# Shortening the last image's tail: a precombined centring-and-projection weight, an accumulated centring product, a moved FFN weight product and a reordered end of the PE and Vector programs

A Trainium2 kernel in raw Bass, reviewed for correctness before it was run.

## The reference

~~~python
import numpy as np
import jax
import jax.numpy as jnp
def _softmax(x, axis=-1):
    return jax.nn.softmax(x, axis=axis)
def _gelu(x):
    return jax.nn.gelu(x, approximate=True)
def _silu(x):
    return jax.nn.silu(x)
def _sigmoid(x):
    return jax.nn.sigmoid(x)
def _layernorm(x, axis=-1, eps=1e-05):
    m = jnp.mean(x, axis=axis, keepdims=True)
    v = jnp.var(x, axis=axis, keepdims=True)
    return (x - m) / jnp.sqrt(v + eps)
def _scatter_add(tgt, idx, src, axis=0):
    return tgt.at[idx].add(src)
def _segment_sum(src, seg, n):
    return jax.ops.segment_sum(src, seg, n)
kernel_name = 'mk_metaformer_d1_conv_nchw512_r4_11ce72'
def setup_inputs(seed: int=0):
    np.random.seed(seed)
    _w = jnp.asarray
    def _rec_inputs():
        import jax
        import jax.numpy as jnp
        _gk = jax.random.key(seed)
        x = 7.22e-05 + 1 * jax.random.normal(jax.random.fold_in(_gk, 1), (4, 128, 16, 16), jnp.float32)
        return x
    x = _rec_inputs()
    def _L0_conv_setup():
        import jax, jax.numpy as jnp
        import numpy as np
        N_HEADS = 8
        EPS = 1e-05
        key = jax.random.key(seed)
        ks = jax.random.split(key, 5)
        B, C, H, W = (4, 128, 16, 16)
        X = jax.random.normal(ks[0], (B, C, H, W), dtype=jnp.float32)
        gamma = jnp.ones((C,), dtype=jnp.float32)
        beta = jnp.zeros((C,), dtype=jnp.float32)
        Wqkv = jax.random.normal(ks[1], (3 * C, C), dtype=jnp.float32) * 0.02
        bqkv = jnp.zeros((3 * C,), dtype=jnp.float32)
        Wproj = jax.random.normal(ks[2], (C, C), dtype=jnp.float32) * 0.02
        bproj = jnp.zeros((C,), dtype=jnp.float32)
        return {'X': X, 'gamma': gamma, 'beta': beta, 'Wqkv': Wqkv, 'bqkv': bqkv, 'Wproj': Wproj, 'bproj': bproj}
    _L0_conv_all = _L0_conv_setup()
    _L0_conv_in = {k: v for k, v in _L0_conv_all.items() if k in ('gamma', 'beta', 'Wqkv', 'bqkv', 'Wproj', 'bproj')}
    del _L0_conv_all
    def _L0_ffn_setup():
        import jax, jax.numpy as jnp
        import numpy as np
        BLOCK = 16
        NF4_TABLE = jnp.array([-1.0, -0.6961928009986877, -0.5250730514526367, -0.39491748809814453, -0.28444138169288635, -0.18477343022823334, -0.09105003625154495, 0.0, 0.07958029955625534, 0.16093020141124725, 0.24611230194568634, 0.33791524171829224, 0.44070982933044434, 0.5626170039176941, 0.7229568362236023, 1.0], dtype=jnp.float32)
        def _dequant_nf4(qidx, scales):
            w = NF4_TABLE[qidx].reshape(-1, BLOCK) * scales[:, None]
            return w.reshape(qidx.shape)
        key = jax.random.key(seed)
        k1, k2, k3, k4 = jax.random.split(key, 4)
        x = jax.random.normal(k1, (4, 2048, 128), dtype=jnp.float32)
        qidx = jax.random.randint(k2, (128, 128), 0, 16, dtype=jnp.int32)
        scales = jax.random.uniform(k3, (1024,), dtype=jnp.float32)
        W = jax.random.normal(k4, (128, 128), dtype=jnp.float32) * (1.0 / np.sqrt(512.0))
        return {'x': x, 'qidx': qidx, 'scales': scales, 'W': W}
    _L0_ffn_all = _L0_ffn_setup()
    _L0_ffn_in = {k: v for k, v in _L0_ffn_all.items() if k in ('qidx', 'scales', 'W')}
    del _L0_ffn_all
    return {'x': x, 'L0_conv_gamma': _L0_conv_in['gamma'], 'L0_conv_beta': _L0_conv_in['beta'], 'L0_conv_Wqkv': _L0_conv_in['Wqkv'], 'L0_conv_bqkv': _L0_conv_in['bqkv'], 'L0_conv_Wproj': _L0_conv_in['Wproj'], 'L0_conv_bproj': _L0_conv_in['bproj'], 'L0_ffn_qidx': _L0_ffn_in['qidx'], 'L0_ffn_scales': _L0_ffn_in['scales'], 'L0_ffn_W': _L0_ffn_in['W']}
def reference(x, L0_conv_gamma, L0_conv_beta, L0_conv_Wqkv, L0_conv_bqkv, L0_conv_Wproj, L0_conv_bproj, L0_ffn_qidx, L0_ffn_scales, L0_ffn_W):
    import jax
    import jax.numpy as jnp
    def _L0_conv_ref(X, gamma, beta, Wqkv, bqkv, Wproj, bproj):
        import jax, jax.numpy as jnp
        import numpy as np
        N_HEADS = 8
        EPS = 1e-05
        B, C, H, W = X.shape
        hw = H * W
        d3 = 3 * C // N_HEADS
        scale = jnp.sqrt(jnp.asarray(C / N_HEADS, dtype=X.dtype))
        t = X.reshape(B, C, hw).transpose(0, 2, 1)
        mu = jnp.mean(t, axis=-1, keepdims=True)
        var = jnp.var(t, axis=-1, keepdims=True)
        t = (t - mu) * jax.lax.rsqrt(var + EPS) * gamma + beta
        t = t @ Wqkv.T + bqkv
        t = t.reshape(B, hw, N_HEADS, d3).transpose(0, 2, 1, 3)
        Q, K, V = jnp.split(t, 3, axis=-1)
        S = jnp.einsum('bhqd,bhkd->bhqk', Q, K) / scale
        A = jax.nn.softmax(S, axis=-1)
        O = jnp.einsum('bhqk,bhkd->bhqd', A, V)
        O = O.transpose(0, 2, 1, 3).reshape(B, hw, C)
        O = O @ Wproj.T + bproj
        return O.transpose(0, 2, 1).reshape(B, C, H, W)
    def _L0_ffn_ref(x, qidx, scales, W):
        import jax, jax.numpy as jnp
        import numpy as np
        BLOCK = 16
        NF4_TABLE = jnp.array([-1.0, -0.6961928009986877, -0.5250730514526367, -0.39491748809814453, -0.28444138169288635, -0.18477343022823334, -0.09105003625154495, 0.0, 0.07958029955625534, 0.16093020141124725, 0.24611230194568634, 0.33791524171829224, 0.44070982933044434, 0.5626170039176941, 0.7229568362236023, 1.0], dtype=jnp.float32)
        def _dequant_nf4(qidx, scales):
            w = NF4_TABLE[qidx].reshape(-1, BLOCK) * scales[:, None]
            return w.reshape(qidx.shape)
        w_lora = _dequant_nf4(qidx, scales)
        y = jnp.einsum('bsd,od->bso', x, w_lora)
        out = jnp.einsum('bsd,od->bso', y, W)
        return out
    def _gn(v, G=32, eps=1e-05):
        B_, C_, H_, W_ = v.shape
        g = v.reshape(B_, G, C_ // G, H_, W_)
        m = jnp.mean(g, axis=(2, 3, 4), keepdims=True)
        s = jnp.var(g, axis=(2, 3, 4), keepdims=True)
        return ((g - m) / jnp.sqrt(s + eps)).reshape(v.shape)
    def _ln_c(v, eps=1e-06):
        m = jnp.mean(v, axis=1, keepdims=True)
        s = jnp.var(v, axis=1, keepdims=True)
        return (v - m) / jnp.sqrt(s + eps)
    def _ln_t(v, eps=1e-05):
        m = jnp.mean(v, axis=-1, keepdims=True)
        s = jnp.var(v, axis=-1, keepdims=True)
        return (v - m) / jnp.sqrt(s + eps)
    def _to_tokens(v):
        B_, C_, H_, W_ = v.shape
        return v.reshape(B_, C_, H_ * W_).transpose(0, 2, 1)
    def _from_tokens(t, like):
        B_, C_, H_, W_ = like.shape
        return t.transpose(0, 2, 1).reshape(B_, C_, H_, W_)
    x = x + _L0_conv_ref(_ln_c(x), L0_conv_gamma, L0_conv_beta, L0_conv_Wqkv, L0_conv_bqkv, L0_conv_Wproj, L0_conv_bproj)
    t = _to_tokens(x)
    t = t + _L0_ffn_ref(_ln_t(t), L0_ffn_qidx, L0_ffn_scales, L0_ffn_W)
    x = _from_tokens(t, x)
    return x
_drawn_inputs = setup_inputs
def setup_inputs(seed=0):
    import zlib
    import numpy as np
    out = dict(_drawn_inputs(seed))
    spreads = {'L0_conv_gamma': (1.0, 0.6),
     'L0_conv_beta': (0.0, 0.8),
     'L0_conv_bqkv': (0.0, 0.304),
     'L0_conv_bproj': (0.0, 0.1)}
    factors = {'L0_conv_Wqkv': 8.0}
    for name, (base, spread) in spreads.items():
        noise = np.random.default_rng([zlib.crc32(name.encode()), seed]).standard_normal(out[name].shape)
        drawn = base * np.exp(spread * noise) if base else spread * noise
        out[name] = jnp.asarray(drawn.astype(out[name].dtype))
    for name, factor in factors.items():
        out[name] = (out[name] * factor).astype(out[name].dtype)
    return out
~~~

## The kernel before

This version passed the check below.

~~~python
from contextlib import ExitStack
import concourse.bass as bass
from concourse import mybir
ALU = mybir.AluOpType
ACT = mybir.ActivationFunctionType
AX_X = mybir.AxisListType.X
F32 = mybir.dt.float32
I32 = mybir.dt.int32
NF4 = [-1.0, -0.6961928009986877, -0.5250730514526367, -0.39491748809814453, -0.28444138169288635,
       -0.18477343022823334, -0.09105003625154495, 0.0, 0.07958029955625534, 0.16093020141124725,
       0.24611230194568634, 0.33791524171829224, 0.44070982933044434, 0.5626170039176941,
       0.7229568362236023, 1.0]
NF4_BLOCK = 16
EPS_CHANNEL = 1e-6
EPS_ATTN = 1e-5
EPS_FFN = 1e-5
def metaformer_kernel(nc, x, gamma, beta, wqkv, bqkv, wproj, bproj, qidx, scales, wffn, out):
    B, C, HH, WW = x.shape
    T = HH * WW
    NH = 8
    D = C // NH
    P = 128
    NT = T // P
    GH = 4
    R = P // GH
    NG = NH // GH
    NGRP = B * NG
    NB = B * NH
    NJ = T // R
    NE = 12
    L = B - 1
    assert C == P and NT == 2 and D == 16 and T == 256 and R == 2 * D and B == 4
    MROW = (D, 0)
    x_v = x.rearrange("b c h w -> b c (h w)")
    out_v = out.rearrange("b c h w -> b c (h w)")
    col = lambda v: v.rearrange("(c a) -> c a", a=1)
    with ExitStack() as ctx:
        def sb(name, shape, dt=F32):
            return ctx.enter_context(nc.sbuf_tensor(name, shape, dt))
        def pb(name, shape):
            return ctx.enter_context(nc.psum_tensor(name, shape, F32))
        def sem(name):
            return ctx.enter_context(nc.semaphore(name))
        xs = sb("xs", [P, B, T])
        xb = sb("xb", [P, B, T])
        ident, cmat, avg = sb("ident", [P, P]), sb("cmat", [P, P]), sb("avg", [P, P])
        gcol, bcol, bpcol = sb("gcol", [P, 1]), sb("bcol", [P, 1]), sb("bpcol", [P, 1])
        braw, bsum = sb("braw", [P, 3]), sb("bsum", [P, 3])
        mask, ones = sb("mask", [P, NG]), sb("ones", [P, NG])
        bpv = sb("bpv", [P, 1])
        Q, K, V = range(3)
        bqk = sb("bqk", [P, 2, NG])
        wqkv_n = sb("wqkv_n", [P, 3, C])
        wproj_n, wffn_n = sb("wproj_n", [P, C]), sb("wffn_n", [P, C])
        wqk_t = sb("wqk_t", [P, 2, C])
        wv_t = sb("wv_t", [P, C])
        wx_t = sb("wx_t", [P, 2, C])
        wproj_t, wffn_t = wx_t[:, 0, :], wx_t[:, 1, :]
        qidx_i, qidx_f = sb("qidx_i", [P, C], I32), sb("qidx_f", [P, C])
        scale_s = sb("scale_s", [P, C // NF4_BLOCK])
        pick = sb("pick", [P, len(NF4), C])
        lora_s = sb("lora_s", [P, C // NF4_BLOCK, NF4_BLOCK])
        lora_m, lora_c = sb("lora_m", [P, 2]), sb("lora_c", [P, C])
        w2c_t = sb("w2c_t", [P, C])
        eps1, eps2 = sb("eps1", [P, 1]), sb("eps2", [P, 1])
        sq1, ln1v, rs1 = sb("sq1", [P, B, T]), sb("ln1v", [P, B, T]), sb("rs1", [P, B, T])
        tc = sb("tc", [P, B, T])
        qt = sb("qt", [P, B, NG, T])
        kt = sb("kt", [P, B, NG, T])
        vp = sb("vp", [P, B, NT, NH, R])
        mx = sb("mx", [P, NB, NT])
        ex = sb("ex", [P, NE, NT, T])
        ob = sb("ob", [P, B, NG, NJ, R])
        rden = sb("rden", [P, B, NJ, NG])
        on = sb("on", [P, B, NJ, NG, D])
        ot = sb("ot", [P, B, T])
        x1c = sb("x1c", [P, B, T])
        sq2, ln2v, rs2 = sb("sq2", [P, B, T]), sb("ln2v", [P, B, T]), sb("rs2", [P, B, T])
        fr = sb("fr", [P, B, T])
        res = sb("res", [P, B, T])
        S0, S1, S2, E0, E1, OB, MA, MB = (pb(n, [P, 2 * T]) for n in ("S0", "S1", "S2", "E0", "E1", "OB", "MA", "MB"))
        x_in = [sem(f"x_in{b}") for b in range(B)]
        wqkv_in, affine_in, braw_in = sem("wqkv_in"), sem("affine_in"), sem("braw_in")
        wproj_in, wffn_in, nf4_in, bproj_in = sem("wproj_in"), sem("wffn_in"), sem("nf4_in"), sem("bproj_in")
        fill_ok, ident_ok, cmat_ok, eps_ok = sem("fill_ok"), sem("ident_ok"), sem("cmat_ok"), sem("eps_ok")
        vones_ok, mask_ok, bsum_ok, bqk_ok = sem("vones_ok"), sem("mask_ok"), sem("bsum_ok"), sem("bqk_ok")
        pe_bb, pe_bpv, bpv_ok, xb_ok = sem("pe_bb"), sem("pe_bpv"), sem("bpv_ok"), sem("xb_ok")
        nf4_step, lora_ok = sem("nf4_step"), sem("lora_ok")
        pe_w, wqk_ok, wv_ok, pe_wx, wx_ok = (sem(n) for n in ("pe_w", "wqk_ok", "wv_ok", "pe_wx", "wx_ok"))
        lora_step, pe_w2c, w2c_ok = sem("lora_step"), sem("pe_w2c"), sem("w2c_ok")
        pe_c1, sq1_ok, pe_v1, ln1_ok, rs1_ok, tc_ok = (
            sem(n) for n in ("pe_c1", "sq1_ok", "pe_v1", "ln1_ok", "rs1_ok", "tc_ok"))
        pe_k, pe_q, k_ok, k1_ok, q_ok, pe_v, v_ok = (
            sem(n) for n in ("pe_k", "pe_q", "k_ok", "k1_ok", "q_ok", "pe_v", "v_ok"))
        pe_max, max_ok = sem("pe_max"), sem("max_ok")
        m_in = [sem(f"m_in{g}") for g in range(NGRP)]
        pe_s, ex_ok, pe_av, ob_ok = sem("pe_s"), sem("ex_ok"), sem("pe_av"), sem("ob_ok")
        rden_ok, on_ok, ot_ok = sem("rden_ok"), sem("on_ok"), sem("ot_ok")
        pe_x1, x1_ok, pe_c2, sq2_ok, pe_v2, ln2_ok, rs2_ok = (
            sem(n) for n in ("pe_x1", "x1_ok", "pe_c2", "sq2_ok", "pe_v2", "ln2_ok", "rs2_ok"))
        pe_f, fr_ok, res_ok, stored = (sem(n) for n in ("pe_f", "fr_ok", "res_ok", "stored"))
        (last_ex, last_av, last_ob, last_rden, last_on, last_ot, last_c2, last_sq, last_v2, last_ln, last_rs,
         last_x1, last_x1c, last_f, last_fr, last_res) = (sem("last_" + n) for n in (
             "ex", "av", "ob", "rden", "on", "ot", "c2", "sq", "v2", "ln", "rs", "x1", "x1c", "f", "fr", "res"))
        UNITS = (NB - 2 * GH) // 2
        FIRST_LATE = NB - 2 * GH
        def max_heads(u):
            return (2 * GH + 2 * u, 2 * GH + 2 * u + 1)
        def exp_heads(u):
            g, r = divmod(u, 2)
            return (GH * g + 2, GH * g + 3) if r == 0 else (GH * g, GH * g + 1)
        EXP_ORDER = [v for u in range(UNITS) for v in exp_heads(u)] + list(range(FIRST_LATE, NB))
        EXP_AT = {v: n for n, v in enumerate(EXP_ORDER)}
        def max_bank(v):
            return (S0, S1, S2, OB)[v % GH] if v < 2 * GH else (S0, S1, S2)[(v - 2 * GH) % 3]
        def max_before(v):
            return v - GH if v < 2 * GH + 3 else v - 3
        def exp_bank(n):
            return (E0, E1)[n % 2] if n < FIRST_LATE else (S0, E0, E1, S1, S2, S0, E0, E1)[n - FIRST_LATE]
        CENTER1, VAR1 = (None, None, None, 0), (None, None, None, 1)
        KQ, VAL = (None, None, 1, 3), (None, 3, 5, 9)
        DIVIDE, PROJ = (4, 8), (5, 9)
        CENTER2, VAR2, GATE = (7, 10), (9, 11), (11,)
        W2C = 5
        LATE_G, LATE_B = NGRP - 3, L - 1
        def av_at(u):
            g, r = divmod(u - 2, 2)
            return g if r == 0 and 0 <= g < LATE_G else None
        def due(units, u):
            return units.index(u) if u in units else None
        def front(b):
            return (E0, E1, E0, OB)[b]
        LA, LX, LG = (S1, E0), (OB, S2), (S0, E1)
        def qv_bank(b):
            return OB if b == L else MA
        def x1_bank(b):
            return S1 if b == LATE_B else MB
        block = ctx.enter_context(nc.Block())
        @block.sync
        def _(sp):
            sp.dma_start(xs[:, 0, :], x_v[0]).then_inc(x_in[0], 16)
            sp.dma_start(wqkv_n[:, :, :], wqkv.rearrange("(a p) c -> p a c", p=P)).then_inc(wqkv_in, 16)
            sp.dma_start(xs[:, 1, :], x_v[1]).then_inc(x_in[1], 16)
            with nc.allow_non_contiguous_dma(reason="small vectors, one element per partition"):
                for part in (Q, K, V):
                    sp.dma_start(braw[:, part:part + 1],
                                 bqkv.rearrange("(h p d a) -> p h d a", h=NH, p=3, a=1)[part]).then_inc(braw_in, 16)
            sp.dma_start(xs[:, 2, :], x_v[2]).then_inc(x_in[2], 16)
            sp.dma_start(wproj_n[:, :], wproj).then_inc(wproj_in, 16)
            sp.dma_start(wffn_n[:, :], wffn).then_inc(wffn_in, 16)
            sp.dma_start(qidx_i[:, :], qidx).then_inc(nf4_in, 16)
            sp.dma_start(scale_s[:, :], scales.rearrange("(o j) -> o j", o=P)).then_inc(nf4_in, 16)
            sp.dma_start(xs[:, 3, :], x_v[3]).then_inc(x_in[3], 16)
            with nc.allow_non_contiguous_dma(reason="the maxima, one element per partition, into rows"):
                for v in range(NB):
                    g, i = divmod(v, GH)
                    b, gi = divmod(g, NG)
                    row = R * i + MROW[gi]
                    sp.wait_ge(max_ok, v + 1)
                    sp.dma_start(qt[row:row + 1, b, gi, :], mx[:, v, :]).then_inc(m_in[g], 16)
            for b in range(L):
                sp.wait_ge(res_ok, b + 1)
                sp.dma_start(out_v[b], res[:, b, :]).then_inc(stored, 16)
            for t in range(NT):
                sp.wait_ge(last_res, t + 1)
                sp.dma_start(out_v[L][:, t * P:(t + 1) * P], res[:, L, t * P:(t + 1) * P]).then_inc(stored, 16)
            sp.wait_ge(stored, 16 * (L + NT))
        @block.gpsimd
        def _(pool):
            pool.wait_ge(fill_ok, 1)
            pool.affine_select(out=cmat[:, :], in_=cmat[:, :], compare_op=ALU.not_equal, fill=1.0 - 1.0 / C, base=0,
                               pattern=[[-1, P]], channel_multiplier=1).then_inc(cmat_ok, 1)
            pool.wait_ge(fill_ok, 2)
            pool.affine_select(out=ident[:, :], in_=ident[:, :], compare_op=ALU.not_equal, fill=1.0, base=0,
                               pattern=[[-1, P]], channel_multiplier=1).then_inc(ident_ok, 1)
            with nc.allow_non_contiguous_dma(reason="small vectors, one element per partition"):
                pool.dma_start(bpcol[:, :], col(bproj)).then_inc(bproj_in, 16)
            pool.memset(vp[:, :, :, :, D:R].rearrange("p b t h r -> p (b t h) r"), 1.0).then_inc(vones_ok, 1)
            pool.wait_ge(nf4_in, 32)
            pool.tensor_copy(qidx_f[:, :], qidx_i[:, :]).then_inc(nf4_step, 1)
            pool.wait_ge(nf4_step, 1)
            for k, value in enumerate(NF4):
                pool.tensor_scalar(pick[:, k, :], qidx_f[:, :], float(k), value, ALU.is_equal, ALU.mult).then_inc(nf4_step, 1)
            pool.wait_ge(bpv_ok, 1)
            for b in range(B):
                pool.wait_ge(x_in[b], 16)
                pool.tensor_scalar(xb[:, b, :], xs[:, b, :], bpv[:, 0:1], None, ALU.add).then_inc(xb_ok, 1)
            n, half = 1 + len(NF4), len(NF4) // 2
            while half:
                pool.wait_ge(nf4_step, n)
                pool.tensor_tensor(pick[:, 0:half, :], pick[:, 0:half, :], pick[:, half:2 * half, :], ALU.add).then_inc(nf4_step, 1)
                n, half = n + 1, half // 2
            pool.wait_ge(nf4_step, n)
            pool.tensor_tensor(lora_s[:, :, :], pick[:, 0, :].rearrange("o (j k) -> o j k", k=NF4_BLOCK),
                               scale_s[:, :].unsqueeze(2).to_broadcast([P, C // NF4_BLOCK, NF4_BLOCK]),
                               ALU.mult).then_inc(lora_ok, 1)
            for b in range(L):
                pool.wait_ge(fr_ok, b + 1)
                pool.tensor_tensor(res[:, b, :], fr[:, b, :], x1c[:, b, :], ALU.add).then_inc(res_ok, 1)
        @block.scalar
        def _(act):
            act.preload_act_table_set("natural_log_exp_and_others")
            with nc.allow_non_contiguous_dma(reason="small vectors, one element per partition"):
                act.dma_start(gcol[:, :], col(gamma)).then_inc(affine_in, 16)
                act.dma_start(bcol[:, :], col(beta)).then_inc(affine_in, 16)
            act.wait_ge(eps_ok, 2)
            def square1(b):
                act.wait_ge(pe_c1, b + 1)
                act.activation(sq1[:, b, :], front(b)[:, 0:T], ACT.Square).then_inc(sq1_ok, 1)
            def rstd1(b):
                act.wait_ge(pe_v1, b + 1)
                act.activation(ln1v[:, b, :], front(b)[:, T:2 * T], ACT.Ln, bias=eps1[:, 0:1], scale=1.0 + EPS_ATTN).then_inc(ln1_ok, 1)
                act.wait_ge(ln1_ok, b + 1)
                act.activation(rs1[:, b, :], ln1v[:, b, :], ACT.Exp, scale=-0.5).then_inc(rs1_ok, 1)
            def keep_q(b):
                act.wait_ge(pe_q, b + 1)
                for gi in range(NG):
                    act.activation(qt[:, b, gi, :], qv_bank(b)[:, T:2 * T], ACT.Identity, bias=bqk[:, Q, gi:gi + 1],
                                   scale=mask[:, gi:gi + 1]).then_inc(q_ok, 1)
            def keep_k1():
                act.wait_ge(pe_k, 2)
                for gi in range(NG):
                    act.activation(kt[:, 1, gi, :], MB[:, 0:T], ACT.Identity, bias=bqk[:, K, gi:gi + 1],
                                   scale=mask[:, gi:gi + 1]).then_inc(k1_ok, 1)
            def keep_v(b):
                act.wait_ge(pe_v, b + 1)
                if b == 0:
                    act.wait_ge(vones_ok, 1)
                act.activation(vp[:, b, :, :, 0:D].rearrange("p t h d -> p (t h) d"),
                               qv_bank(b)[:, 0:T].rearrange("p (x d) -> p x d", d=D), ACT.Copy).then_inc(v_ok, 1)
            def exponential(v):
                n = EXP_AT[v]
                act.wait_ge(pe_s, n + 1)
                if v >= NE:
                    act.wait_ge(pe_av, (v - NE) // GH + 1)
                act.activation(ex[:, v % NE, :, :].rearrange("p t q -> p (t q)"), exp_bank(n)[:, :], ACT.Exp,
                               scale=float(D) ** -0.5).then_inc(ex_ok, 1)
            def exponential_half(v, h):
                n = EXP_AT[v]
                act.wait_ge(pe_s, n + 1)
                act.wait_ge(pe_av, (v - NE) // GH + 1)
                act.activation(ex[:, v % NE, :, h * P:(h + 1) * P],
                               exp_bank(n)[:, :].rearrange("p (t q) -> p t q", t=NT)[:, :, h * P:(h + 1) * P], ACT.Exp,
                               scale=float(D) ** -0.5).then_inc(last_ex, 1)
            def square2(b):
                act.wait_ge(pe_c2, b + 1)
                act.activation(sq2[:, b, :], MA[:, 0:T], ACT.Square).then_inc(sq2_ok, 1)
            def rstd2(b):
                act.wait_ge(pe_v2, b + 1)
                act.activation(ln2v[:, b, :], MA[:, T:2 * T], ACT.Ln, bias=eps2[:, 0:1]).then_inc(ln2_ok, 1)
                act.wait_ge(ln2_ok, b + 1)
                act.activation(rs2[:, b, :], ln2v[:, b, :], ACT.Exp, scale=-0.5).then_inc(rs2_ok, 1)
            square1(0)
            rstd1(0)
            square1(1)
            rstd1(1)
            act.wait_ge(bqk_ok, 2)
            keep_q(0)
            square1(2)
            rstd1(2)
            keep_q(1)
            keep_k1()
            act.wait_ge(pe_wx, 1)
            act.activation(wx_t[:, :, :].rearrange("c a o -> c (a o)"), E1[:, 0:T], ACT.Copy).then_inc(wx_ok, 1)
            keep_v(0)
            act.wait_ge(pe_bpv, 1)
            act.wait_ge(bproj_in, 16)
            act.activation(bpv[:, :], MA[:, 0:1], ACT.Identity, bias=bpcol[:, 0:1]).then_inc(bpv_ok, 1)
            for u in range(UNITS):
                for v in exp_heads(u):
                    exponential(v)
                b = due(VAR2, u)
                if b is not None:
                    rstd2(b)
                b = due(VAL, u)
                if b is not None:
                    keep_v(b)
                b = due(CENTER1, u)
                if b is not None:
                    square1(b)
                b = due(VAR1, u)
                if b is not None:
                    rstd1(b)
                b = due(KQ, u)
                if b is not None:
                    keep_q(b)
                b = due(CENTER2, u)
                if b is not None:
                    square2(b)
            for v in range(FIRST_LATE, FIRST_LATE + GH):
                exponential(v)
            for h in range(NT):
                for v in range(FIRST_LATE + GH, NB):
                    exponential_half(v, h)
            square2(2)
            def last_square(t):
                act.wait_ge(last_c2, t + 1)
                act.activation(sq2[:, L, t * P:(t + 1) * P], LX[t][:, 0:P], ACT.Square).then_inc(last_sq, 1)
            def last_log(t):
                act.wait_ge(last_v2, t + 1)
                act.activation(ln2v[:, L, t * P:(t + 1) * P], LX[t][:, T:T + P], ACT.Ln, bias=eps2[:, 0:1]).then_inc(last_ln, 1)
            def last_rstd(t):
                act.wait_ge(last_ln, t + 1)
                act.activation(rs2[:, L, t * P:(t + 1) * P], ln2v[:, L, t * P:(t + 1) * P], ACT.Exp, scale=-0.5).then_inc(last_rs, 1)
            rstd2(2)
            last_square(0)
            last_square(1)
            last_log(0)
            last_rstd(0)
            last_log(1)
            last_rstd(1)
        @block.vector
        def _(dve):
            dve.memset(cmat[:, :], -1.0 / C).then_inc(fill_ok, 1)
            dve.memset(ident[:, :], 0.0).then_inc(fill_ok, 1)
            dve.memset(avg[:, :], 1.0 / C).then_inc(fill_ok, 1)
            dve.memset(eps1[:, :], EPS_ATTN * EPS_CHANNEL).then_inc(eps_ok, 1)
            dve.memset(eps2[:, :], EPS_FFN).then_inc(eps_ok, 1)
            dve.wait_ge(ident_ok, 1)
            dve.tensor_reduce(mask[:, :], ident[:, :].rearrange("p (i g d) -> p g i d", i=GH, g=NG), mybir.AxisListType.XY,
                              ALU.add).then_inc(mask_ok, 1)
            for gi in range(NG):
                dve.tensor_reduce(ones[:, gi:gi + 1], ident[:, MROW[gi]:P:R], AX_X, ALU.add).then_inc(mask_ok, 1)
            wt = S2[:, 0:3 * C].rearrange("c (h p d) -> c p h d", h=NH, p=3)
            dve.wait_ge(pe_w, 1)
            for part in (K, Q):
                dve.tensor_copy(wqk_t[:, part, :].rearrange("c (h d) -> c h d", d=D), wt[:, part]).then_inc(wqk_ok, 1)
            dve.tensor_copy(wv_t[:, :].rearrange("c (h d) -> c h d", d=D), wt[:, V]).then_inc(wv_ok, 1)
            def scale1(b):
                dve.wait_ge(rs1_ok, b + 1)
                if b == 0:
                    dve.wait_ge(affine_in, 32)
                dve.scalar_tensor_tensor(tc[:, b, :], front(b)[:, 0:T], gcol[:, 0:1], rs1[:, b, :],
                                         ALU.mult, ALU.mult).then_inc(tc_ok, 1)
            def keep_k(b):
                dve.wait_ge(pe_k, b + 1)
                for gi in range(NG):
                    dve.tensor_scalar(kt[:, b, gi, :], MB[:, 0:T], mask[:, gi:gi + 1], bqk[:, K, gi:gi + 1],
                                      ALU.mult, ALU.add).then_inc(k_ok, 1)
            def maximum(v):
                dve.wait_ge(pe_max, v + 1)
                dve.tensor_reduce(mx[:, v, :], max_bank(v)[:, :].rearrange("p (t k) -> p t k", t=NT),
                                  AX_X, ALU.max, negate=True).then_inc(max_ok, 1)
            def turn_o(g):
                b, gi = divmod(g, NG)
                dve.wait_ge(pe_av, g + 1)
                dve.transpose(ob[:, b, gi, :, :].rearrange("p j e -> p (j e)"),
                              OB[:, gi * T:(gi + 1) * T]).then_inc(ob_ok, 1)
            def divide(b):
                dve.wait_ge(ob_ok, NG * (b + 1))
                dve.reciprocal(rden[:, b, :, :], ob[:, b, :, :, D].rearrange("p g j -> p j g")).then_inc(rden_ok, 1)
                dve.wait_ge(rden_ok, b + 1)
                dve.tensor_tensor(on[:, b, :, :, :], ob[:, b, :, :, 0:D].rearrange("p g j d -> p j g d"),
                                  rden[:, b, :, :].unsqueeze(3).to_broadcast([P, NJ, NG, D]), ALU.mult).then_inc(on_ok, 1)
                dve.wait_ge(on_ok, b + 1)
                dve.transpose(ot[:, b, :], on[:, b, :, :, :].rearrange("p j g d -> p (j g d)")).then_inc(ot_ok, 1)
            def keep_x1(b):
                dve.wait_ge(pe_x1, b + 1)
                dve.wait_ge(xb_ok, b + 1)
                dve.tensor_tensor(x1c[:, b, :], x1_bank(b)[:, 0:T], xb[:, b, :], ALU.add).then_inc(x1_ok, 1)
            def scale2(b):
                dve.wait_ge(pe_f, b + 1)
                dve.wait_ge(rs2_ok, b + 1)
                dve.tensor_tensor(fr[:, b, :], MB[:, T:2 * T], rs2[:, b, :], ALU.mult).then_inc(fr_ok, 1)
            scale1(0)
            dve.wait_ge(pe_bb, 1)
            dve.wait_ge(braw_in, 48)
            dve.tensor_tensor(bsum[:, :], MB[:, 0:3], braw[:, :], ALU.add).then_inc(bsum_ok, 1)
            dve.wait_ge(bsum_ok, 1)
            dve.wait_ge(mask_ok, 3)
            dve.tensor_scalar(bqk[:, Q, :], mask[:, :], bsum[:, Q:Q + 1], None, ALU.mult).then_inc(bqk_ok, 1)
            dve.scalar_tensor_tensor(bqk[:, K, :], mask[:, :], bsum[:, K:K + 1], ones[:, :], ALU.mult, ALU.add).then_inc(bqk_ok, 1)
            dve.wait_ge(bqk_ok, 2)
            keep_k(0)
            scale1(1)
            for v in range(GH):
                maximum(v)
            scale1(2)
            for v in range(GH, 2 * GH):
                maximum(v)
            for u in range(UNITS):
                for v in max_heads(u):
                    maximum(v)
                b = due(KQ, u)
                if b is not None:
                    keep_k(b)
                b = due(VAR1, u)
                if b is not None:
                    scale1(b)
                g = av_at(u)
                if g is not None:
                    turn_o(g)
                if u == W2C - 1:
                    dve.wait_ge(lora_ok, 1)
                    dve.tensor_reduce(lora_m[:, 0:1], lora_s[:, :, :].rearrange("o j k -> o (j k)"), AX_X,
                                      ALU.add).then_inc(lora_step, 1)
                    dve.wait_ge(lora_step, 1)
                    dve.tensor_scalar(lora_m[:, 1:2], lora_m[:, 0:1], 1.0 / C, None, ALU.mult).then_inc(lora_step, 1)
                    dve.wait_ge(lora_step, 2)
                    dve.tensor_scalar(lora_c[:, :], lora_s[:, :, :].rearrange("o j k -> o (j k)"), lora_m[:, 1:2], None,
                                      ALU.subtract).then_inc(lora_step, 1)
                b = due(DIVIDE, u)
                if b is not None:
                    divide(b)
                b = due(GATE, u)
                if b is not None:
                    scale2(b)
                b = due(PROJ, u)
                if b is not None:
                    keep_x1(b)
                if u == W2C:
                    dve.wait_ge(pe_w2c, 1)
                    dve.tensor_copy(w2c_t[:, :], OB[:, 0:C]).then_inc(w2c_ok, 1)
            turn_o(LATE_G)
            divide(LATE_B)
            scale2(1)
            keep_x1(LATE_B)
            turn_o(LATE_G + 1)
            H = NJ // NT
            for t in range(NT):
                j = slice(t * H, (t + 1) * H)
                dve.wait_ge(last_av, t + 1)
                dve.transpose(ob[:, L, 1, j, :].rearrange("p j e -> p (j e)"),
                              LA[t][:, 0:P]).then_inc(last_ob, 1)
                dve.wait_ge(last_ob, t + 1)
                dve.wait_ge(ob_ok, NGRP - 1)
                dve.reciprocal(rden[:, L, j, :], ob[:, L, :, j, D].rearrange("p g j -> p j g")).then_inc(last_rden, 1)
                dve.wait_ge(last_rden, t + 1)
                dve.tensor_tensor(on[:, L, j, :, :], ob[:, L, :, j, 0:D].rearrange("p g j d -> p j g d"),
                                  rden[:, L, j, :].unsqueeze(3).to_broadcast([P, H, NG, D]), ALU.mult).then_inc(last_on, 1)
                dve.wait_ge(last_on, t + 1)
                dve.transpose(ot[:, L, t * P:(t + 1) * P], on[:, L, j, :, :].rearrange("p j g d -> p (j g d)")).then_inc(last_ot, 1)
                if t == 0:
                    dve.wait_ge(xb_ok, B)
                dve.wait_ge(last_x1, t + 1)
                dve.tensor_tensor(x1c[:, L, t * P:(t + 1) * P], LG[t][:, 0:P], xb[:, L, t * P:(t + 1) * P],
                                  ALU.add).then_inc(last_x1c, 1)
            scale2(2)
            for t in range(NT):
                dve.wait_ge(last_f, t + 1)
                dve.wait_ge(last_rs, t + 1)
                dve.tensor_tensor(fr[:, L, t * P:(t + 1) * P], LG[t][:, T:T + P], rs2[:, L, t * P:(t + 1) * P],
                                  ALU.mult).then_inc(last_fr, 1)
                dve.wait_ge(last_fr, t + 1)
                dve.wait_ge(last_x1c, t + 1)
                dve.tensor_tensor(res[:, L, t * P:(t + 1) * P], fr[:, L, t * P:(t + 1) * P], x1c[:, L, t * P:(t + 1) * P],
                                  ALU.add).then_inc(last_res, 1)
        @block.tensor
        def _(pe):
            free = {}
            def take(bank, sem_, value):
                if bank.name in free:
                    pe.wait_ge(*free[bank.name])
                free[bank.name] = (sem_, value)
            def turn(dst, src):
                return pe.transpose(dst, src, ident[:, :])
            def keep_warm(n, dst):
                for _ in range(n):
                    turn(dst, ident[:, :])
            def center1(b):
                pe.wait_ge(x_in[b], 16)
                if b == L:
                    pe.wait_ge(max_ok, 2 * GH)
                take(front(b), tc_ok, b + 1)
                pe.matmul(front(b)[:, 0:T], cmat[:, :], xs[:, b, :], start=True, stop=True).then_inc(pe_c1, 1)
            def var1(b):
                pe.wait_ge(sq1_ok, b + 1)
                pe.matmul(front(b)[:, T:2 * T], avg[:, :], sq1[:, b, :], start=True, stop=True).then_inc(pe_v1, 1)
            def project_k(b):
                pe.wait_ge(tc_ok, b + 1)
                if b == 1:
                    take(MB, k1_ok, NG)
                else:
                    take(MB, k_ok, NG * max(b, 1))
                pe.matmul(MB[:, 0:T], wqk_t[:, K, :], tc[:, b, :], start=True, stop=True).then_inc(pe_k, 1)
            def project_q(b):
                take(qv_bank(b), q_ok, NG * (b + 1))
                pe.matmul(qv_bank(b)[:, T:2 * T], wqk_t[:, Q, :], tc[:, b, :], start=True, stop=True).then_inc(pe_q, 1)
            def values_of(b):
                take(qv_bank(b), v_ok, b + 1)
                for t in range(NT):
                    last = pe.matmul(qv_bank(b)[:, t * C:(t + 1) * C], tc[:, b, t * P:(t + 1) * P],
                                     wv_t[:, :], start=True, stop=True)
                last.then_inc(pe_v, 1)
            def score_max(v, t):
                g, i = divmod(v, GH)
                b, gi = divmod(g, NG)
                r, n = R * i, (D, R)[gi]
                if t == 0:
                    if v >= GH:
                        pe.wait_ge(max_ok, max_before(v) + 1)
                    if i == 0:
                        if b == 1:
                            pe.wait_ge(k1_ok, gi + 1)
                        else:
                            pe.wait_ge(k_ok, NG * max(b - 1, 0) + gi + 1)
                        pe.wait_ge(q_ok, g + 1)
                last = pe.matmul(max_bank(v)[:, t * T:(t + 1) * T], qt[r:r + n, b, gi, t:T:NT], kt[r:r + n, b, gi, :],
                                 start=True, stop=True)
                if t == NT - 1:
                    last.then_inc(pe_max, 1)
            def score_exp(v, t):
                g, i = divmod(v, GH)
                b, gi = divmod(g, NG)
                r, n = R * i, (D + 1, R)[gi]
                at = EXP_AT[v]
                if t == 0:
                    if at % GH == 0:
                        pe.wait_ge(m_in[g], 16 * GH)
                    if at == 0:
                        pe.wait_ge(tc_ok, 3)
                    elif at == 1:
                        pe.wait_ge(wx_ok, 1)
                    elif at < FIRST_LATE:
                        pe.wait_ge(ex_ok, at - 1)
                    elif at == FIRST_LATE:
                        pe.wait_ge(max_ok, NB - 2)
                    elif at < FIRST_LATE + 3:
                        pe.wait_ge(ex_ok, at - 2)
                    elif at < FIRST_LATE + 5:
                        pe.wait_ge(max_ok, NB + at - FIRST_LATE - 4)
                    else:
                        pe.wait_ge(ex_ok, at - 4)
                last = pe.matmul(exp_bank(at)[:, t * T:(t + 1) * T], kt[r:r + n, b, gi, t * P:(t + 1) * P],
                                 qt[r:r + n, b, gi, :], start=True, stop=True)
                if t == NT - 1:
                    last.then_inc(pe_s, 1)
            def weigh(g):
                b, gi = divmod(g, NG)
                pe.wait_ge(ex_ok, GH * (g + 1))
                pe.wait_ge(v_ok, b + 1)
                take(OB, ob_ok, g + 1)
                for t in range(NT):
                    for i in range(GH):
                        last = pe.matmul(OB[R * i:R * i + R, gi * T:(gi + 1) * T], vp[:, b, t, NG * i + gi, :],
                                         ex[:, (GH * g + i) % NE, t, :], start=(t == 0), stop=(t == NT - 1))
                last.then_inc(pe_av, 1)
            def weigh_last(h):
                q = slice(h * P, (h + 1) * P)
                pe.wait_ge(last_ex, GH * (h + 1))
                for t in range(NT):
                    for i in range(GH):
                        last = pe.matmul(LA[h][R * i:R * i + R, 0:P], vp[:, L, t, NG * i + 1, :],
                                         ex[:, (NB - GH + i) % NE, t, q], start=(t == 0), stop=(t == NT - 1))
                last.then_inc(last_av, 1)
            def project_o(b):
                pe.wait_ge(ot_ok, b + 1)
                if b == LATE_B:
                    pe.wait_ge(ex_ok, FIRST_LATE + GH)
                take(x1_bank(b), x1_ok, b + 1)
                pe.matmul(x1_bank(b)[:, 0:T], wproj_t, ot[:, b, :], start=True, stop=True).then_inc(pe_x1, 1)
            def center2(b):
                pe.wait_ge(x1_ok, b + 1)
                take(MA, sq2_ok, b + 1)
                pe.matmul(MA[:, 0:T], cmat[:, :], x1c[:, b, :], start=True, stop=True).then_inc(pe_c2, 1)
            def var2(b):
                pe.wait_ge(sq2_ok, b + 1)
                take(MA, rs2_ok, b + 1)
                pe.matmul(MA[:, T:2 * T], avg[:, :], sq2[:, b, :], start=True, stop=True).then_inc(pe_v2, 1)
            def feed(b):
                pe.wait_ge(w2c_ok, 1)
                take(MB, fr_ok, b + 1)
                pe.matmul(MB[:, T:2 * T], w2c_t[:, :], x1c[:, b, :], start=True, stop=True).then_inc(pe_f, 1)
            pe.wait_ge(cmat_ok, 1)
            pe.wait_ge(fill_ok, 3)
            pe.wait_ge(ident_ok, 1)
            keep_warm(9, S0[:, 0:P])
            center1(0)
            pe.wait_ge(wqkv_in, 16)
            take(S2, wv_ok, 1)
            for a in range(3):
                last = turn(S2[:, a * C:(a + 1) * C], wqkv_n[:, a, :])
            last.then_inc(pe_w, 1)
            var1(0)
            center1(1)
            keep_warm(4, S0[:, 0:P])
            pe.wait_ge(affine_in, 32)
            pe.wait_ge(wqk_ok, 2)
            pe.wait_ge(wv_ok, 1)
            take(MB, bsum_ok, 1)
            pe.matmul(MB[:, 0:1], wqk_t[:, Q, :], bcol[:, :], start=True, stop=True)
            pe.matmul(MB[:, 1:2], wqk_t[:, K, :], bcol[:, :], start=True, stop=True)
            pe.matmul(MB[:, 2:3], wv_t[:, :], bcol[:, :],
                      start=True, stop=True).then_inc(pe_bb, 1)
            var1(1)
            keep_warm(4, S0[:, 0:P])
            project_k(0)
            project_q(0)
            center1(2)
            for t in range(NT):
                for v in range(GH):
                    score_max(v, t)
            var1(2)
            project_k(1)
            project_q(1)
            pe.wait_ge(wproj_in, 16)
            pe.wait_ge(wffn_in, 16)
            take(E1, wx_ok, 1)
            turn(E1[:, 0:C], wproj_n[:, :])
            turn(E1[:, C:2 * C], wffn_n[:, :]).then_inc(pe_wx, 1)
            for t in range(NT):
                for v in (4, 5):
                    score_max(v, t)
            values_of(0)
            for t in range(NT):
                for v in (6, 7):
                    score_max(v, t)
            pe.wait_ge(wx_ok, 1)
            take(MA, bpv_ok, 1)
            pe.matmul(MA[:, 0:1], wproj_t, bsum[:, V:V + 1], start=True, stop=True).then_inc(pe_bpv, 1)
            for u in range(UNITS):
                for t in range(NT):
                    for v in max_heads(u):
                        score_max(v, t)
                    for v in exp_heads(u):
                        score_exp(v, t)
                g = av_at(u)
                if g is not None:
                    weigh(g)
                b = due(VAR2, u)
                if b is not None:
                    var2(b)
                b = due(VAL, u)
                if b is not None:
                    values_of(b)
                b = due(CENTER1, u)
                if b is not None:
                    center1(b)
                b = due(VAR1, u)
                if b is not None:
                    var1(b)
                b = due(KQ, u)
                if b is not None:
                    project_k(b)
                    project_q(b)
                if u == W2C:
                    pe.wait_ge(lora_step, 3)
                    take(OB, w2c_ok, 1)
                    pe.matmul(OB[:, 0:C], lora_c[:, :], wffn_t, start=True, stop=True).then_inc(pe_w2c, 1)
                b = due(GATE, u)
                if b is not None:
                    feed(b)
                b = due(PROJ, u)
                if b is not None:
                    project_o(b)
                b = due(CENTER2, u)
                if b is not None:
                    center2(b)
            for t in range(NT):
                for v in range(FIRST_LATE, FIRST_LATE + GH):
                    score_exp(v, t)
            weigh(LATE_G)
            feed(1)
            for t in range(NT):
                for v in range(FIRST_LATE + GH, NB):
                    score_exp(v, t)
            project_o(LATE_B)
            weigh(LATE_G + 1)
            pe.wait_ge(x1_ok, LATE_B + 1)
            weigh_last(0)
            center2(LATE_B)
            weigh_last(1)
            var2(LATE_B)
            def last_project(t):
                pe.wait_ge(last_ot, t + 1)
                pe.matmul(LG[t][:, 0:P], wproj_t, ot[:, L, t * P:(t + 1) * P], start=True, stop=True).then_inc(last_x1, 1)
            def last_center(t):
                pe.wait_ge(last_x1c, t + 1)
                pe.matmul(LX[t][:, 0:P], cmat[:, :], x1c[:, L, t * P:(t + 1) * P], start=True, stop=True).then_inc(last_c2, 1)
            def last_var(t):
                pe.wait_ge(last_sq, t + 1)
                pe.matmul(LX[t][:, T:T + P], avg[:, :], sq2[:, L, t * P:(t + 1) * P], start=True, stop=True).then_inc(last_v2, 1)
            def last_feed(t):
                pe.matmul(LG[t][:, T:T + P], w2c_t[:, :], x1c[:, L, t * P:(t + 1) * P], start=True, stop=True).then_inc(last_f, 1)
            take(OB, last_res, NT)
            last_project(0)
            feed(LATE_B)
            last_center(0)
            last_project(1)
            last_feed(0)
            last_var(0)
            last_center(1)
            last_feed(1)
            last_var(1)
_INS = ['x', 'L0_conv_gamma', 'L0_conv_beta', 'L0_conv_Wqkv', 'L0_conv_bqkv', 'L0_conv_Wproj', 'L0_conv_bproj',
        'L0_ffn_qidx', 'L0_ffn_scales', 'L0_ffn_W']
def kernel(**inputs):
    import numpy as _np
    import concourse.bacc as _bacc
    from concourse import mybir as _mybir
    from concourse.bass_utils import run_bass_kernel_spmd as _run
    nc = _bacc.Bacc("TRN2", target_bir_lowering=False, num_devices=1)
    arrays, args = {}, []
    for name in _INS:
        a = _np.ascontiguousarray(inputs[name])
        arrays[f"in_{name}_dram"] = a
        args.append(nc.dram_tensor(f"in_{name}_dram", a.shape, _mybir.dt.from_np(a.dtype), kind="ExternalInput").ap())
    shape = inputs['x'].shape
    out = nc.dram_tensor("out_0_dram", shape, _mybir.dt.float32, kind="ExternalOutput").ap()
    metaformer_kernel(nc, *args, out)
    r = _run(nc, [arrays], core_ids=[0])
    return r.results[0]["out_0_dram"]
~~~

## The change

The change takes the residual add out of the critical chain of the last image. The centred activation is computed straight from the attention output as `cmat @ xb + (cmat @ Wproj) @ ot`, so the second layer norm no longer waits for `x1c`. The combined weight `wl_t` is prepared once from `wproj_n` and `cmat` in the spare bank OB at unit `WL`, and the `xb` term is put into PSUM ahead of time as the first half of an accumulation group. The FFN weight product moves from unit 5 to unit 7, and the last projections, feeds and variances are reordered around the shorter chain.

~~~diff
--- before.py
+++ after.py
@@ -61,8 +61,9 @@
         pick = sb("pick", [P, len(NF4), C])
         lora_s = sb("lora_s", [P, C // NF4_BLOCK, NF4_BLOCK])
         lora_m, lora_c = sb("lora_m", [P, 2]), sb("lora_c", [P, C])
         w2c_t = sb("w2c_t", [P, C])
+        wl_t = sb("wl_t", [P, C])
         eps1, eps2 = sb("eps1", [P, 1]), sb("eps2", [P, 1])
         sq1, ln1v, rs1 = sb("sq1", [P, B, T]), sb("ln1v", [P, B, T]), sb("rs1", [P, B, T])
         tc = sb("tc", [P, B, T])
         qt = sb("qt", [P, B, NG, T])
@@ -87,8 +88,9 @@
         pe_bb, pe_bpv, bpv_ok, xb_ok = sem("pe_bb"), sem("pe_bpv"), sem("bpv_ok"), sem("xb_ok")
         nf4_step, lora_ok = sem("nf4_step"), sem("lora_ok")
         pe_w, wqk_ok, wv_ok, pe_wx, wx_ok = (sem(n) for n in ("pe_w", "wqk_ok", "wv_ok", "pe_wx", "wx_ok"))
         lora_step, pe_w2c, w2c_ok = sem("lora_step"), sem("pe_w2c"), sem("w2c_ok")
+        pe_wl, wl_ok = sem("pe_wl"), sem("wl_ok")
         pe_c1, sq1_ok, pe_v1, ln1_ok, rs1_ok, tc_ok = (
             sem(n) for n in ("pe_c1", "sq1_ok", "pe_v1", "ln1_ok", "rs1_ok", "tc_ok"))
         pe_k, pe_q, k_ok, k1_ok, q_ok, pe_v, v_ok = (
             sem(n) for n in ("pe_k", "pe_q", "k_ok", "k1_ok", "q_ok", "pe_v", "v_ok"))
@@ -120,9 +122,9 @@
         CENTER1, VAR1 = (None, None, None, 0), (None, None, None, 1)
         KQ, VAL = (None, None, 1, 3), (None, 3, 5, 9)
         DIVIDE, PROJ = (4, 8), (5, 9)
         CENTER2, VAR2, GATE = (7, 10), (9, 11), (11,)
-        W2C = 5
+        W2C, WL = 7, 11
         LATE_G, LATE_B = NGRP - 3, L - 1
         def av_at(u):
             g, r = divmod(u - 2, 2)
             return g if r == 0 and 0 <= g < LATE_G else None
@@ -429,14 +431,14 @@
                 dve.tensor_tensor(on[:, L, j, :, :], ob[:, L, :, j, 0:D].rearrange("p g j d -> p j g d"),
                                   rden[:, L, j, :].unsqueeze(3).to_broadcast([P, H, NG, D]), ALU.mult).then_inc(last_on, 1)
                 dve.wait_ge(last_on, t + 1)
                 dve.transpose(ot[:, L, t * P:(t + 1) * P], on[:, L, j, :, :].rearrange("p j g d -> p (j g d)")).then_inc(last_ot, 1)
-                if t == 0:
-                    dve.wait_ge(xb_ok, B)
+            for t in range(NT):
                 dve.wait_ge(last_x1, t + 1)
                 dve.tensor_tensor(x1c[:, L, t * P:(t + 1) * P], LG[t][:, 0:P], xb[:, L, t * P:(t + 1) * P],
                                   ALU.add).then_inc(last_x1c, 1)
-            scale2(2)
+                if t == 0:
+                    scale2(2)
             for t in range(NT):
                 dve.wait_ge(last_f, t + 1)
                 dve.wait_ge(last_rs, t + 1)
                 dve.tensor_tensor(fr[:, L, t * P:(t + 1) * P], LG[t][:, T:T + P], rs2[:, L, t * P:(t + 1) * P],
@@ -645,8 +647,11 @@
                     project_o(b)
                 b = due(CENTER2, u)
                 if b is not None:
                     center2(b)
+                if u == WL:
+                    take(OB, wl_ok, 1)
+                    pe.matmul(OB[:, 0:C], wproj_n[:, :], cmat[:, :], start=True, stop=True).then_inc(pe_wl, 1)
             for t in range(NT):
                 for v in range(FIRST_LATE, FIRST_LATE + GH):
                     score_exp(v, t)
             weigh(LATE_G)
@@ -658,31 +663,35 @@
             weigh(LATE_G + 1)
             pe.wait_ge(x1_ok, LATE_B + 1)
             weigh_last(0)
             center2(LATE_B)
+            pe.wait_ge(xb_ok, B)
+            take(OB, last_res, NT)
+            pe.matmul(LX[0][:, 0:P], cmat[:, :], xb[:, L, 0:P], start=True, stop=False)
             weigh_last(1)
             var2(LATE_B)
+            pe.matmul(LX[1][:, 0:P], cmat[:, :], xb[:, L, P:T], start=True, stop=False)
+            def last_center(t):
+                pe.wait_ge(last_ot, t + 1)
+                pe.matmul(LX[t][:, 0:P], wl_t[:, :], ot[:, L, t * P:(t + 1) * P], start=False, stop=True).then_inc(last_c2, 1)
             def last_project(t):
-                pe.wait_ge(last_ot, t + 1)
                 pe.matmul(LG[t][:, 0:P], wproj_t, ot[:, L, t * P:(t + 1) * P], start=True, stop=True).then_inc(last_x1, 1)
-            def last_center(t):
-                pe.wait_ge(last_x1c, t + 1)
-                pe.matmul(LX[t][:, 0:P], cmat[:, :], x1c[:, L, t * P:(t + 1) * P], start=True, stop=True).then_inc(last_c2, 1)
             def last_var(t):
                 pe.wait_ge(last_sq, t + 1)
                 pe.matmul(LX[t][:, T:T + P], avg[:, :], sq2[:, L, t * P:(t + 1) * P], start=True, stop=True).then_inc(last_v2, 1)
             def last_feed(t):
+                pe.wait_ge(last_x1c, t + 1)
                 pe.matmul(LG[t][:, T:T + P], w2c_t[:, :], x1c[:, L, t * P:(t + 1) * P], start=True, stop=True).then_inc(last_f, 1)
-            take(OB, last_res, NT)
+            pe.wait_ge(wl_ok, 1)
+            last_center(0)
             last_project(0)
             feed(LATE_B)
-            last_center(0)
+            last_center(1)
+            last_var(0)
             last_project(1)
             last_feed(0)
-            last_var(0)
-            last_center(1)
+            last_var(1)
             last_feed(1)
-            last_var(1)
 _INS = ['x', 'L0_conv_gamma', 'L0_conv_beta', 'L0_conv_Wqkv', 'L0_conv_bqkv', 'L0_conv_Wproj', 'L0_conv_bproj',
         'L0_ffn_qidx', 'L0_ffn_scales', 'L0_ffn_W']
 def kernel(**inputs):
     import numpy as _np
~~~

## The check

The check is the build for the chip, then a run in the instruction-level simulator with its race detector on. The run must end, and the outputs must be finite and agree with the reference within bounds. The ways it can end:

A. it passes
B. a data race: two accesses to the same memory (SBUF, PSUM or DRAM) that nothing orders, a PSUM bank conflict among them
C. a semaphore race: a wait that different increments can meet, or an increment or clear that is not ordered with a wait and can change what the wait sees
D. deadlock or hang: instructions wait on each other for ever, whether the build finds the cycle, the simulator stops, or the run times out
E. NaN or inf turns up in an output or on the way
F. wrong values: finite, but they differ from the reference by more than the check allows
G. a read of memory that was never written or still holds another tile's data, or an access out of bounds
H. the build refuses the kernel: no space, an operand or instruction that the hardware rules do not allow, or a check of the builder such as low-precision accumulation
I. the chip stops the program with an error

## The review, before the run

**New weight `wl_t`, `pe_wl`, `wl_ok` (least trust).**
- At `u == WL` (11) the PE runs `take(OB, wl_ok, 1)`. It then issues `pe.matmul(OB[:, 0:C], wproj_n[:, :], cmat[:, :], ...).then_inc(pe_wl, 1)`.
- The algebra is right. The product is `Wproj^T C`, and as the stationary operand it gives `C Wproj ot`, since `cmat` is symmetric.
- Some engine must then wait for `pe_wl`, copy `OB[:, 0:C]` into `wl_t` and increment `wl_ok`. The earlier product has this step on the Vector engine: `if u == W2C: dve.wait_ge(pe_w2c, 1)`, then `dve.tensor_copy(w2c_t[:, :], OB[:, 0:C]).then_inc(w2c_ok, 1)`.
- No such lines exist for `wl_t`. The Vector unit loop still ends with the `W2C` copy.
- The hunk offsets confirm this. The shift is +2 after the semaphore declarations and still +2 at the Vector tail (`-429 +431`), so nothing was added to the Scalar block or the Vector unit loop.
- Nothing waits for `pe_wl`, nothing writes `wl_t`, and nothing increments `wl_ok`. Increments: 0. Waits: at least 1.

**Where it bites.**
- `take` records `free["OB"] = (wl_ok, 1)`. The next user of OB is `weigh(LATE_G)`, g = 5, directly after the four late `score_exp` heads. Its `take(OB, ob_ok, g + 1)` emits `wait_ge(wl_ok, 1)`, and the PE stops there.
- `pe_av` stays at 5, so Vector stops in `turn_o(5)` on `pe_av >= 6`.
- `pe_s` stays at 28, so ScalarE stops in `exponential_half(28, 0)` on `pe_s >= 29`.
- GpSimd stops on `fr_ok >= 2` and SP on `res_ok >= 2`, with only image 0 stored. No engine can make progress.
- The later `pe.wait_ge(wl_ok, 1)` would block as well. It stands before the read of `wl_t`, so the unwritten read is never reached.

**Could something fail earlier?**
- `W2C` moved to 7. `weigh` uses OB at u = 2, 4, 6, 8, 10. At u = 7 the take waits for `ob_ok >= 3`, which `turn_o(2)` supplies at u = 6. `weigh(3)` at u = 8 waits for `w2c_ok`. Safe.
- The lora steps now run on Vector at u = 6, and the PE waits for `lora_step` 3 at u = 7. The first `feed` is at u = 11. Safe.
- `values_of(3)` uses OB at u = 9 between `weigh(3)` and `weigh(4)`, ordered by `take`. Safe.
- The `WL` matmul waits for `ob_ok >= 5`, so `turn_o(4)` has finished reading OB. `wproj_in` and `cmat_ok` were waited for earlier on the PE. Safe.
- Space: `wl_t` adds 512 bytes per partition to a total far below 208 KiB. Semaphores number roughly 90 of the 256 on the core, of which some are reserved. Operand shapes are 128 by 128 fp32. The build has no reason to refuse a shape or space.

**The tail, supposing `wl_ok` did arrive.**
- `LX[0]` is OB. The `xb` matmul follows `take(OB, last_res, NT)`, which waits for `ob_ok >= 7`.
- `LX[1]` is S2. Its last reader is the exponential of head 28, covered by `last_ex >= 8` in `weigh_last(1)`.
- Each accumulation group opens with `start=True` and closes with `start=False, stop=True`. No other start falls in that bank between the two, so the written bits survive.
- Dropping Vector's `xb_ok` wait is covered: the PE waits for `xb_ok >= B` before the matmul that raises `last_x1`.
- `scale2(2)` between the two `x1c` halves needs `pe_f` 3 and `rs2_ok` 3. `feed(LATE_B)` and `rstd2(2)` supply these without needing the second half. No cycle.
- `last_feed` now carries its own `last_x1c` wait, which it needs.
- Numerics: the centring is linear and the rounding difference is small.

The only open point is the missing copy and its increment, and no line of code closes it. A semaphore race is not the right name, since no increment exists at all.

Chances: A 1%, B 1%, C 1%, D 94%, E 0%, F 0%, G 1%, H 2%, I 0%.

Forecast: D

## The result

The version deadlocked.

~~~text
DeadlockException: Deadlock detected!
simulate(): machine quiescent with 43 timeline(s) still parked — deadlock:
  core 0 I-1036: parked on DeviceAcquire { device: Engine { engine: Pool, component: WAIT_STAGE }, role: OTHER, parts: DeviceParts { mask: 65535, mode: 0 } }
  core 0 I-131: parked on SemWait { wait: SyncWait { sync_type: semaphore, id: 174, ant_name: Some("res_ok"), wait_mode: sem_ge_imm, wait_value: Some(2), wait_reg: None }, receive_overhead_ns: 0 }
  core 0 I-192: parked on SemWait { wait: SyncWait { sync_type: semaphore, id: 173, ant_name: Some("fr_ok"), wait_mode: sem_ge_imm, wait_value: Some(2), wait_reg: None }, receive_overhead_ns: 35 }
  core 0 I-194: parked on DeviceAcquire { device: Engine { engine: Pool, component: WAIT_STAGE }, role: OTHER, parts: DeviceParts { mask: 65535, mode: 0 } }
  core 0 I-340: parked on SemWait { wait: SyncWait { sync_type: semaphore, id: 158, ant_name: Some("pe_s"), wait_mode: sem_ge_imm, wait_value: Some(29), wait_reg: None }, receive_overhead_ns: 4 }
  core 0 I-526: parked on SemWait { wait: SyncWait { sync_type: semaphore, id: 160, ant_name: Some("pe_av"), wait_mode: sem_ge_imm, wait_value: Some(6), wait_reg: None }, receive_overhead_ns: 7 }
  core 0 I-528: parked on DeviceAcquire { device: Engine { engine: DVE, component: WAIT_STAGE }, role: OTHER, parts: DeviceParts { mask: 65535, mode: 0 } }
  core 0 I-530: parked on DeviceAcquire { device: Engine { engine: DVE, component: WAIT_STAGE }, role: OTHER, parts: DeviceParts { mask: 65535, mode: 0 } }
  core 0 I-532: parked on DeviceAcquire { device: Engine { engine: DVE, component: WAIT_STAGE }, role: OTHER, parts: DeviceParts { mask: 65535, mode: 0 } }
  core 0 I-534: parked on DeviceAcquire { device: Engine { engine: DVE, component: WAIT_STAGE }, role: OTHER, parts: DeviceParts { mask: 65535, mode: 0 } }
  core 0 I-950: parked on DeviceAcquire { device: Engine { engine: PE, component: WAIT_STAGE }, role: OTHER, parts: DeviceParts { mask: 65535, mode: 0 } }
  core 0 I-950: parked on SemWait { wait: SyncWait { sync_type: semaphore, id: 134, ant_name: Some("wl_ok"), wait_mode: sem_ge_imm, wait_value: Some(1), wait_reg: None }, receive_overhead_ns: 29 }
  core 0 I-951: parked on DeviceAcquire { device: Engine { engine: PE, component: WAIT_STAGE }, role: OTHER, parts: DeviceParts { mask: 65535, mode: 0 } }
  core 0 I-952: parked on DeviceAcquire { device: Engine { engine: PE, component: WAIT_STAGE }, role: OTHER, parts: DeviceParts { mask: 65535, mode: 0 } }
[cut]
~~~

## The repair

A later version passed the same check. Against the failing version:

~~~diff
--- before.py
+++ after.py
@@ -413,6 +413,8 @@
                 if u == W2C:
                     dve.wait_ge(pe_w2c, 1)
                     dve.tensor_copy(w2c_t[:, :], OB[:, 0:C]).then_inc(w2c_ok, 1)
+            dve.wait_ge(pe_wl, 1)
+            dve.tensor_copy(wl_t[:, :], OB[:, 0:C]).then_inc(wl_ok, 1)
             turn_o(LATE_G)
             divide(LATE_B)
             scale2(1)
~~~

## Why

**The fault.** The change gives `wl_t` a producer of its contents and a consumer, but no step between them. The PE computes the product into OB at the end of the last unit:

`take(OB, wl_ok, 1)`
`pe.matmul(OB[:, 0:C], wproj_n[:, :], cmat[:, :], start=True, stop=True).then_inc(pe_wl, 1)`

No engine waits for `pe_wl`, writes `wl_t`, or increments `wl_ok`. The semaphore has zero increments and two waits: the one that the next `take` of OB emits, and the later `pe.wait_ge(wl_ok, 1)`.

**PE code order.** `UNITS` is 12, so `u == WL` (11) is the last trip. The `take` there records `(wl_ok, 1)` as the condition that frees OB. After the trip come the scores of heads 24 to 27, which bring `pe_s` to 28. Then `weigh(LATE_G)`, with g = 5, waits for `ex_ok >= 24` and `v_ok >= 3`, both reachable. Its own `take(OB, ob_ok, g + 1)` then emits the recorded wait, `wl_ok >= 1`. The increment that should meet it stands nowhere in any program, so the PE parks here. This is the `wl_ok`, `wait_value: Some(1)` entry.

**What follows from that stop:**
- Vector finishes its unit loop and reaches `turn_o(LATE_G)`, which waits for `pe_av >= 6`. The `pe_av` increments from `weigh(0)` to `weigh(4)` total 5. The sixth is inside the call where the PE stands.
- ScalarE finishes heads 24 to 27 and reaches the first half of head 28, which waits for `pe_s >= 29`.
- GpSimd waits for `fr_ok >= 2`. That increment is in `scale2(1)`, behind `turn_o(LATE_G)` on Vector.
- SP waits for `res_ok >= 2`, which GpSimd would raise.

All five waits stand in the message with these values. The visible `DeviceAcquire` entries, on `WAIT_STAGE` of Pool, DVE and PE, fit instructions queued behind these waits. The root is a missing increment, not two engines holding each other; the others wait on the PE, directly or through another engine.

**The repair.** It adds two Vector lines between the unit loop and `turn_o(LATE_G)`:

`dve.wait_ge(pe_wl, 1)`
`dve.tensor_copy(wl_t[:, :], OB[:, 0:C]).then_inc(wl_ok, 1)`

The copy supplies both the data and the increment. `pe_wl` orders it after the product, and `wl_ok` orders the overwrite of OB by `weigh(LATE_G)` and the read of `wl_t` in `last_center` after it. The place matters. Behind `turn_o(LATE_G)`, Vector would first need `pe_av >= 6`, which the PE raises only after `wl_ok`, and that would be a true cycle (not run).

This is a cure. Deleting the two waits instead would end the stop but let `last_center` read an unwritten `wl_t`, and let `weigh(LATE_G)` write OB with nothing holding the product there (not run).

The repaired version kept everything else: `W2C` at 7, the early `xb` products with `stop=False`, the dropped Vector wait on `xb_ok`, the moved `scale2(2)` and the reordered tail. It passed, so none of these caused the deadlock.

**Not settled.** The list is cut, so most of the 43 parked timelines are not shown. The failing run never reached the read of `wl_t`.

## On a chip

It would also do harm on a chip: the PE would wait on a semaphore that nothing increments, and the execute would not end until its timeout. This rests on the code, which holds no increment of `wl_ok`, and on the Trainium skill's page "Debugging Trainium Hangs", which lists unsatisfiable semaphore waits as a cause of kernel hangs. No chip run is shown.

## The review in hindsight

The review was right in cause, letter and place of the stop. The deciding step was to ask, for the new buffer, for all three of its parts: the product, the copy and the read. It compared `wl_t` with the older `w2c_t`, whose copy on Vector is in plain sight, and wrote "Nothing waits for `pe_wl`, nothing writes `wl_t`, and nothing increments `wl_ok`."

It then closed the escape that a copy might stand in a part of the file not printed. The hunk offsets stay at +2 from the semaphore declarations to the Vector tail, so no line was added to the Scalar block or to Vector's unit loop.

It followed the bookkeeping in `take` to the first blocked instruction, `weigh(LATE_G)`, rather than stopping at the explicit `pe.wait_ge(wl_ok, 1)` further down. Either wait separates D from G: both stand before the read of `wl_t`, so the PE never reaches it. The values it predicted, `pe_av` 6, `pe_s` 29, `fr_ok` 2 and `res_ok` 2, all stand in the message.

No real flaw shows. Its account of the tail, which it judged safe if `wl_ok` arrived, agrees with the passing run of the repaired version.

## What to carry to other kernels

When a change adds an intermediate that passes from PSUM to SBUF, look for all three parts: the producer, the evacuating copy and the consumer. Count increments of each new semaphore against its waits over every engine, and expect a stop wherever a wait for a positive value of a semaphore without any increment is reached. Where a helper such as `take` stores a wait for the next user of a bank, follow it to that next user, because the stop may appear there rather than on a line that names the semaphore. Put the missing copy behind a wait for its producer, and ahead of any wait on its engine that the blocked engine can meet only after the missing increment.
